# A change to a kernel

A Trainium2 kernel in raw Bass. Each change is traced through the code before it is run; then its result is given, and at the end why.

## The inputs

From the reference program:

~~~python
kernel_name = 'mk_perceiver_d1_seqx_r4_dd0b7d'
~~~

The reference program's inputs, by name, type and shape:

~~~text
x: float32 [16, 64, 256]
ctx_1024: float32 [16, 1601, 256]
L0_xattn_Wq: float32 [256, 512]
L0_xattn_Wk: float32 [256, 512]
L0_xattn_Wv: float32 [256, 512]
L0_xattn_Wo: float32 [512, 256]
L0_xattn_bo: float32 [256]
L0_attn_Wq: float32 [256, 256]
L0_attn_bq: float32 [256]
L0_attn_Wk: float32 [256, 256]
L0_attn_bk: float32 [256]
L0_attn_Wv: float32 [256, 256]
L0_attn_bv: float32 [256]
L0_attn_Wo: float32 [256, 256]
L0_attn_bo: float32 [256]
L0_ffn_w_gate: float32 [1024, 256]
L0_ffn_w_up: float32 [1024, 256]
L0_ffn_w_down: float32 [256, 1024]
~~~

## The kernel

This version passes the check below. Parts that the changes do not touch are left out, as marked.

~~~python
from contextlib import ExitStack
import concourse.bass as bass
from concourse import mybir
F32 = mybir.dt.float32
F32R = mybir.dt.float32r
BF16 = mybir.dt.bfloat16
ACT = mybir.ActivationFunctionType
ALU = mybir.AluOpType
AX = mybir.AxisListType
P = 128
BANK = 512
ROUND = 1.5 * 2.0 ** 23
MASKED = -1e30
def perceiver_layer(nc, a, out):
    NB, S, D = a["x"].shape
    M = a["ctx_nat"].shape[1]
    HID = a["xWq"].shape[1]
    DH = 64
    NH = HID // DH
    SCALE = DH ** -0.5
    KD = D // P
    NJ = NH // 2
    NQ = NH * S
    NT = -(-M // P)
    LAST = M - (NT - 1) * P
    NC = -(-M // BANK)
    CW = -(-M // (2 * NC)) * 2
    CH = [(c, min(c + CW, M)) for c in range(0, M, CW)]
    GR = [(t, min(t + 4, NT)) for t in range(0, NT, 4)]
    MP = M + M % 2
    ROWS = NB * S
    RT = ROWS // P
    EPS = 1e-5
    NG = len(GR)
    NS = NJ * NC
    AH, AD = 16, D // 16
    HO = P // AD
    F = a["w_gate"].shape[1]
    FT = F // P
    QMAX, QEPS = 127.0, 1e-5
# ... lines 41 to 43 left out
    with ExitStack() as ctx:
        def sb(name, shape, dt=F32):
            return ctx.enter_context(nc.sbuf_tensor(name, shape, dt))
        def sem(name):
            return ctx.enter_context(nc.semaphore(name))
        ps = [ctx.enter_context(nc.psum_tensor(f"bank{i}", [P, BANK], F32)) for i in range(8)]
# ... lines 50 to 70 left out
        qs_hi, qs_lo = (t[:, 1, :, :].rearrange("p k (m b r) -> p (k m) b r", m=2, b=2) for t in (acc_hi, acc_lo))
        prob = sb("prob", [P, 2, NJ, M])
        pt_hi = sb("pt_hi", [P, 2, NQ], F32R)
        pt_lo = sb("pt_lo", [P, 2, NQ], F32R)
        cmax = sb("cmax", [P, 2, NJ, NC])
        nmax = sb("nmax", [P, 2, NJ])
        rsum = sb("rsum", [P, 2, NJ])
        rinv = sb("rinv", [P, 2, NJ])
        stats = sb("stats", [P, RT, 6])
        mv = sb("mv", [P, RT, 2])
        veps = sb("veps", [P, RT])
        rstd = sb("rstd", [P, RT])
        nhalf = sb("nhalf", [P, RT])
        prob1 = prob[:, 1, :, :].rearrange("p j m -> p (j m)")
        def xn(r):
            return prob1[:, r * D:(r + 1) * D]
# ... lines 87 to 89 left out
        PW = 2 * P
# ... lines 91 to 103 left out
        hid_k = sb("hid_k", [P, 3])
        prob0 = prob[:, 0, :, :].rearrange("p j m -> p (j m)")
        w_raw = [prob0[:, n * KD * F:(n + 1) * KD * F] for n in range(3)]
        sq_raw = raw_t[:, :, :, :].rearrange("p a k n -> p a (k n)")
        ct_hi_f = ct_hi[:, :, :].rearrange("p k m -> p (k m)")
        ct_lo_f = ct_lo[:, :, :].rearrange("p k m -> p (k m)")
        def parts_at(m, n):
            return tuple(f[:, m:m + n * D].rearrange("p (k d) -> p k d", k=n) for f in (ct_hi_f, ct_lo_f))
        WO1, (AQ, AK, AV, AO) = parts_at(0, NJ), (parts_at(NJ * D + i * KD * D, KD) for i in range(4))
        both = prob[:, :, :, :].rearrange("p t j m -> p t (j m)")
        x_a = both[:, :, 0:D]
        q_sb = both[:, 0, D:D + KD * PW].rearrange("p (t o r) -> p t o r", t=2, o=KD)
# ... lines 116 to 134 left out
        def pair_parts(at, n, w):
            return tuple(f[:, at:at + n * w].rearrange("p (k r) -> p k r", k=n) for f in (cn_hi_f, cn_lo_f))
# ... lines 137 to 140 left out
        VC = 4 * AD + 2
# ... lines 142 to 155 left out
        (amax, aclip, ainv, ascale, a2, c_h, hmax, hraw, habs, hinv, hscale, out_k) = (
            sb(name, [P, 2]) for name in ("amax", "aclip", "ainv", "ascale", "a2", "c_h", "hmax", "hraw", "habs", "hinv",
                                          "hscale", "out_k"))
        wkT = prob[:, 0, 1, 0:NJ * D].rearrange("p (k n) -> p k n", k=NJ)
        wv = prob[:, 0, 2, 0:KD * HID].rearrange("p (k n) -> p k n", k=KD)
        ld_x = [sem(f"ld_x{h}") for h in range(2)]
        ld_wq = sem("ld_wq")
# ... lines 163 to 187 left out
        exp_ok = sem("exp_ok")
        rinv_ok = sem("rinv_ok")
        prob_ok = sem("prob_ok")
        turn_ok = sem("turn_ok")
        pt_hi_ok = sem("pt_hi_ok")
# ... lines 193 to 201 left out
        T = {name: sem("t_" + name) for name in (
            "heads_hi", "heads_lo", "y1", "x1", "stats1", "mv1", "var1", "rstd1", "xn1", "xt", "xt_hi", "xt_lo",
            "k_ps", "q_ps", "v_ps", "k_sb", "q_sb", "k_act", "k_dve", "v_sb", "score", "smax", "shifted", "exp",
            "turned", "turned_out", "pv", "rinv", "o", "ot", "ot_hi", "ot_lo", "y2", "bias",
            "x2", "kept", "stats2", "mv2", "var2", "rstd2", "xn2", "amax", "aclip", "ainv", "ascale",
            "xround", "xq", "xqt", "xqt_out", "gate", "up", "relu", "relu2", "hid", "hmax", "a2", "c", "hraw", "habs",
# ... lines 208 to 228 left out
        def is_last(p):
            return isinstance(p, int) and p == RT // 2 - 1
        ACT_HEADS = 5
        keys = k_sb.rearrange("p t o (b s) -> p t (o b) s", b=2)
        PAIRS = NB // 2
        def q_bank(h, j):
            return score_ps[0] if h == 1 and j == 0 else misc_ps[j % 2]
        def starts(b):
            return isinstance(b, int) and b == 0
        NG_Q = 2 * KD
        FOLD_AT = 6
        pair_ps = [b[:, :].rearrange("p (j b r) -> p j b r", j=2, b=2) for b in misc_ps]
        block = ctx.enter_context(nc.Block())
        def cols(t):
            return P if t < NT - 1 else LAST
        def group(n):
            return (n % 2, n // 2) if n < 2 * NC else (n // NC, n % NC)
        def slot(par, t):
            return (NT * par + t) % 2
        @block.sync
        def _(sp):
            def load_t(b, c):
                lo, hi = CH[c]
                sp.dma_start(raw_t[:, c % 2, :, 0:hi - lo],
                             a["ctx_t"][b, :, lo:hi].rearrange("(k p) m -> p k m", p=P)).then_inc(ld_t[c % 2], 16)
            def load_n(b, g):
                lo, hi = GR[g]
                if hi < NT:
                    sp.dma_start(raw_n[:, g % 2, :, :],
                                 a["ctx_nat"][b, lo * P:hi * P, :].rearrange("(t p) d -> p t d", p=P)
                                 ).then_inc(ld_n[g % 2], 16)
                else:
                    sp.dma_start(raw_n[0:LAST, g % 2, 0, :], a["ctx_nat"][b, lo * P:M, :]).then_inc(ld_n[g % 2], 16)
            def batch(b, more_t, more_n):
                if more_t:
                    for c in (0, 1):
# ... lines 265 to 267 left out
                load_n(b, 3)
                if more_n:
                    for g in (0, 1):
                        sp.wait_ge(n_lo_ok, b * NG + 3 + g)
                        load_n(b + 1, g)
                if more_t:
                    for c in (2, 3):
                        sp.wait_ge(t_lo_ok, b * NC + (2 * NC - 1 + c))
                        load_t(b + 2, c)
                if more_n:
                    sp.wait_ge(n_lo_ok, b * NG + NG + 1)
                    load_n(b + 1, 2)
# ... lines 280 to 301 left out
            def load_square(n, slot_, names):
                k = 4 // len(names)
                for m, name in enumerate(names):
                    sp.dma_start(sq_raw[:, slot_, m * k * D:(m + 1) * k * D].rearrange("p (k n) -> p k n", k=k),
                                 a[name].rearrange("(k p) n -> p k n", p=P)).then_inc(ld_sq[n], 16)
# ... lines 307 to 338 left out
            def split_t(b, c):
                lo, hi = CH[c]
                pool.wait_ge(t_hi_ok, b * NC + c + 1)
                pool.tensor_tensor(ct_lo[:, :, lo:hi], raw_t[:, c % 2, :, 0:hi - lo],
                                   ct_hi[:, :, lo:hi].bitcast(F32), ALU.subtract).then_inc(t_lo_ok, 1)
            def split_n(b, g):
                lo, hi = GR[g]
                n = cols(hi - 1)
                pool.wait_ge(n_hi_ok, b * NG + g + 1)
                pool.tensor_tensor(cn_lo[0:n, lo:hi, :], raw_n[0:n, g % 2, 0:hi - lo, :],
                                   cn_hi[0:n, lo:hi, :].bitcast(F32), ALU.subtract).then_inc(n_lo_ok, 1)
# ... lines 350 to 387 left out
                               ALU.add).then_inc(bo_ok, 1)
            for c in range(NC):
                split_t(1, c)
            batch(0, 0, False, True)
            with pool.Fori(0, PAIRS - 2) as i:
                batch(i * 2 + 1, i, False, True)
                batch(i * 2 + 2, i + 1, True, True)
            batch(NB - 3, PAIRS - 2, False, True)
            batch(NB - 2, PAIRS - 1, False, False)
            def split_square(n, slot_):
                pool.wait_ge(sq_hi_ok, n + 1)
                pool.tensor_tensor(ct_lo_f[:, n * 4 * D:(n + 1) * 4 * D], sq_raw[:, slot_, :],
                                   ct_hi_f[:, n * 4 * D:(n + 1) * 4 * D].bitcast(F32), ALU.subtract
                                   ).then_inc(sq_lo_ok, 1)
            split_square(0, 0)
            split_n(NB - 1, 1)
            split_square(1, 1)
            split_n(NB - 1, 2)
            split_n(NB - 1, 3)
            pool.wait_ge(n_lo_ok, NB * NG)
            pool.memset(raw_n_f[:, 0:2 * FT * VC], 0.0).then_inc(zero_v, 1)
            pool.wait_ge(zero_v, 1)
            for h in range(2):
                pool.memset(v_blk[h * S:(h + 1) * S, :, :, 4 * AD + h:4 * AD + h + 1], 1.0).then_inc(zero_v, 1)
            pool.wait_ge(zero_v, 3)
            split_square(2, 0)
            pool.wait_ge(ld_bo2, 16)
            def rstd_of(n, stage, p):
                pool.wait_ge(T["var" + stage], p + 1)
                pool.tensor_tensor(rstd_p[:, n, :], var_p[:, n, :], nhalf[:, 0:2], ALU.pow).then_inc(T["rstd" + stage], 1)
            def keep_x(p):
                pool.tensor_copy(xs[:, bass.ds(p * 2, 2), :], x_f).then_inc(T["kept"], 1)
            def add_bias(p):
                pool.wait_ge(T["xn1"], p * 2 + 2)
                if not starts(p):
                    pool.wait_ge(T["xn2"], p * 2)
                    pool.wait_ge(T["kept"], p)
                pool.tensor_tensor(x_f, x_a, bo2_bc.unsqueeze(1).broadcast_to([P, 2, D]), ALU.add
                                   ).then_inc(T["bias"], 1)
            rstd_of(0, "1", 0)
            pool.wait_ge(wq8_ok, 2)
            add_bias(0)
            with pool.Fori(0, RT // 2 - 1) as i:
                rstd_of(0, "1", i + 1)
                rstd_of(1, "2", i)
                keep_x(i)
                add_bias(i + 1)
            rstd_of(1, "2", RT // 2 - 1)
            keep_x(RT // 2 - 1)
        @block.scalar
        def _(act):
            def split_t(b, c, scored):
                lo, hi = CH[c]
                if scored:
                    act.wait_ge(score_ok, b * NS + (c + 1 - NC))
                act.wait_ge(ld_t[c % 2], (b * 2 + (c // 2 + 1)) * 16)
                act.activation(ct_hi[:, :, lo:hi], raw_t[:, c % 2, :, 0:hi - lo], ACT.Copy).then_inc(t_hi_ok, 1)
            def split_n(b, g, read):
                lo, hi = GR[g]
                n = cols(hi - 1)
                if read:
                    act.wait_ge(pv_ok, b * NT + (hi - NT))
                act.wait_ge(ld_n[g % 2], (b * 2 + (g // 2 + 1)) * 16)
                act.activation(cn_hi[0:n, lo:hi, :], raw_n[0:n, g % 2, 0:hi - lo, :], ACT.Copy).then_inc(n_hi_ok, 1)
            def exps(b, par, j):
                act.wait_ge(nmax_ok, b * 3 + max(j, 1))
                act.activation(prob[:, par, j, :], prob[:, par, j, :], ACT.Exp, bias=nmax[:, par, j:j + 1],
                               scale=1.0, accum_out=rsum[:, par, j:j + 1]).then_inc(exp_ok, 1)
            def split_qp(pair, g):
                m, k = g // KD, g % KD
                act.wait_ge(qp_ok, pair * NG_Q + (g + 1))
                act.activation(qp_hi[:, :, k, 2 * m * P:2 * (m + 1) * P].rearrange("p b (j r) -> p j b r", j=2),
                               pair_ps[g % 2], ACT.Copy).then_inc(qp_hi_ok, 1)
            def split_acc(b, par):
                act.wait_ge(pv_ok, b * NT + NT)
                for k in range(KD):
                    act.activation(acc_hi[:, par, k, :], acc_ps[par][k][:, :], ACT.Copy).then_inc(acc_hi_ok, 1)
            def split_p(b, par, t):
                s, n = slot(par, t), cols(t)
                act.wait_ge(turn_ok, b * NT + (t + 1))
                act.activation(pt_hi[0:n, s, :], turn_ps[s][0:n, :], ACT.Copy).then_inc(pt_hi_ok, 1)
            def heads_in(p):
                act.activation(h_in[0], heads[:, :, bass.ds(p * PW, PW)], ACT.Copy).then_inc(T["heads_hi"], 1)
            def split_square(n, slot_):
                act.wait_ge(ld_sq[n], 16 if n == 0 else 32)
                act.activation(ct_hi_f[:, n * 4 * D:(n + 1) * 4 * D], sq_raw[:, slot_, :], ACT.Copy).then_inc(sq_hi_ok, 1)
            def batch(b, par, pair, fold, more_t, more_n=True):
                for t in range(NT):
                    if t < NT - 1:
                        split_p(b, par, t + 1)
                    elif more_n:
                        split_p(b + 1, 1 - par, 0)
                    if t == 0 and not starts(b):
                        split_acc(b - 1, 1 - par)
                    if t in (1, 3):
                        split_n(b, (t + 1) // 2, False)
                    if t == 5:
                        split_n(b, 3, False)
                    if more_n and t in (4, 5, 6, 8):
                        exps(b + 1, 1 - par, min(t - 4, 3))
                    if fold and FOLD_AT < t <= FOLD_AT + NG_Q:
                        split_qp(pair + 1, t - FOLD_AT - 1)
                    if more_t and t == 7:
                        split_t(b + 2, 0, True)
                        split_t(b + 2, 1, True)
                    if more_n and t == 9:
                        split_n(b + 1, 0, True)
                    if more_t and t in (11, 12):
                        split_t(b + 2, t - 9, True)
                    if not more_n and t == 6:
                        heads_in(0)
                    if not more_n and t == 11:
                        split_square(2, 0)
            def take_rows(h):
                for r in range(h * RT // 2, (h + 1) * RT // 2):
                    act.wait_ge(xt_ok, r + 1)
                    act.activation(xnT[:, :, r * P:(r + 1) * P],
                                   turn_ps[r % 2][:, 0:D].rearrange("p (k q) -> p k q", k=KD), ACT.Copy
                                   ).then_inc(xt_out, 1)
            take_rows(0)
            split_t(0, 0, False)
            split_t(0, 1, False)
            def take_q(h, js):
                for j in js:
                    act.wait_ge(q_ok, h * NJ + j + 1)
                    act.activation(heads[:, j, h * BANK:(h + 1) * BANK], q_bank(h, j)[:, :], ACT.Copy).then_inc(q_out, 1)
            take_q(0, range(NJ))
            split_qp(0, 0)
            split_qp(0, 1)
            take_rows(1)
            take_q(1, (0,))
            split_qp(0, 2)
            split_qp(0, 3)
            split_t(0, 2, False)
            split_t(0, 3, False)
            split_n(0, 0, False)
            exps(0, 0, 0)
            exps(0, 0, 1)
            split_t(1, 0, True)
            split_t(1, 1, True)
            exps(0, 0, 2)
            take_q(1, (1,))
            exps(0, 0, 3)
            take_q(1, (2, 3))
            split_p(0, 0, 0)
            split_t(1, 2, True)
            split_t(1, 3, True)
            batch(0, 0, 0, True, True)
            with act.Fori(0, PAIRS - 2) as i:
                batch(i * 2 + 1, 1, i, False, True)
                batch(i * 2 + 2, 0, i + 1, True, True)
            batch(NB - 3, 1, PAIRS - 2, False, True)
            batch(NB - 2, 0, PAIRS - 1, False, False)
            split_square(0, 0)
            split_square(1, 1)
            batch(NB - 1, 1, PAIRS - 1, False, False, False)
            def round_weights(n):
                act.wait_ge(wscale_ok, 1)
                act.activation(w_raw[n], w_raw[n], ACT.Copy, bias=ROUND, scale=w_scale[:, n:n + 1]).then_inc(wround_ok, 1)
            round_weights(0)
            split_acc(NB - 1, 1)
            round_weights(1)
            act.wait_ge(ld_b, 48)
            act.activation(bias_q[:, :], bias_qkv[:, 0, :], ACT.Copy, scale=AD ** -0.5).then_inc(biasq_ok, 1)
            act.wait_ge(biasq_ok, 1)
            def split_x(p):
                act.wait_ge(T["xt"], p + 1)
                act.activation(xT[0], a_ps[2][:, :].rearrange("p (k r) -> p k r", k=KD), ACT.Copy).then_inc(T["xt_hi"], 1)
            def take_qk(p):
                for name, o_sb_, bank, bias, scale in (("k", k_sb, 0, bias_qkv[:, 1, :], 1.0),
                                                       ("q", q_sb, 2, bias_q[:, :], AD ** -0.5)):
                    act.wait_ge(T[name + "_ps"], p + 1)
                    for o in range(KD):
                        act.activation(o_sb_[:, :, o, :], a_ps[bank][:, o * PW:(o + 1) * PW].rearrange("p (t r) -> p t r", t=2),
                                       ACT.Identity, bias=bias[:, o:o + 1], scale=scale).then_inc(T[name + "_sb"], 1)
                    if name == "k":
                        act.wait_ge(T["k_sb"], p * 2 + 2)
                        for h in range(ACT_HEADS):
                            act.activation(k_blk[:, :, :, h, :], keys, ACT.Copy, scale=own[:, h:h + 1]
                                           ).then_inc(T["k_act"], 1)
            def take_gate(p):
                for t in range(2):
                    act.wait_ge(T["gate"], p * 2 + (t + 1))
                    for o in range(2):
                        act.activation(relu[:, t, o * BANK:(o + 1) * BANK], f_ps[2 * t + o][:, :], ACT.Relu
                                       ).then_inc(T["relu"], 1)
            def square_gate(p):
                for t in range(2):
                    act.wait_ge(T["relu"], p * 4 + (2 * t + 2))
                    act.activation(relu[:, t, :], relu[:, t, :], ACT.Square).then_inc(T["relu2"], 1)
            def exp_turn(p):
                for t in range(2):
                    act.wait_ge(T["shifted"], p * 4 + (2 * t + 2))
                    act.activation(soft[:, t, :, :], soft[:, t, :, :], ACT.Exp).then_inc(T["exp"], 1)
                for t in range(2):
                    act.wait_ge(T["turned"], p * 2 + (t + 1))
                    for o in range(2):
                        act.activation(pT[:, t, 4 * o:4 * o + 4, :],
                                       a_ps[2 * t + o][:, :].rearrange("p (g r) -> p g r", g=4), ACT.Copy
                                       ).then_inc(T["turned_out"], 1)
            def round_hidden(p):
                act.wait_ge(T["hscale"], p + 1)
                for t in range(2):
                    act.activation(hid[:, t, :], hid[:, t, :], ACT.Copy, bias=ROUND, scale=hscale[:, t:t + 1]
                                   ).then_inc(T["hround"], 1)
            def split_o(p):
                act.wait_ge(T["ot"], p + 1)
                for k in range(KD):
                    act.activation(oT[0][:, k, :], a_ps[1][:, k * PW:(k + 1) * PW], ACT.Identity,
                                   bias=bias_qkv[:, 2, k:k + 1], scale=1.0).then_inc(T["ot_hi"], 1)
            def take_hq(p):
                for t in range(2):
                    act.wait_ge(T["ht"], p * 2 + (t + 1))
                    act.activation(hqT[:, t, :], f_ps[2 * t][:, :].bitcast(BF16), ACT.Copy).then_inc(T["ht_out"], 1)
            def step(pa, pf):
                if pa is not None:
                    split_x(pa)
                    if pf is None:
                        round_weights(2)
                    take_qk(pa)
                if pa is not None and not is_last(pa):
                    heads_in(pa + 1)
                if pf is not None:
                    take_gate(pf)
                    square_gate(pf)
                if pa is not None:
                    exp_turn(pa)
                if pa is not None:
                    split_o(pa)
                if pf is not None:
                    round_hidden(pf)
                    take_hq(pf)
            step(0, None)
            with act.Fori(0, RT // 2 - 2) as i:
                step(i + 1, i)
            step(RT // 2 - 1, RT // 2 - 2)
            step(None, RT // 2 - 1)
        @block.vector
        def _(dve):
            def take_scores(b, par, n):
                j, c = group(n)
                lo, hi = CH[c]
                dve.wait_ge(score_ok, b * NS + (n + 1))
                dve.tensor_scalar(prob[:, par, j, lo:hi], score_ps[n % 2][:, 0:hi - lo], SCALE, None,
                                  ALU.mult, ALU.max, accum_out=cmax[:, par, j, c:c + 1]).then_inc(score_out, 1)
            def row_max(b, par, j):
                lo = 0 if j == 1 else j
                dve.wait_ge(score_out, b * NS + (j + 1) * NC)
                dve.tensor_reduce(nmax[:, par, lo:j + 1], cmax[:, par, lo:j + 1, :],
                                  AX.X, ALU.max, negate=True).then_inc(nmax_ok, 1)
            def normalise(b, par, j):
                dve.wait_ge(exp_ok, b * NJ + (j + 1))
                dve.reciprocal(rinv[:, par, j:j + 1], rsum[:, par, j:j + 1]).then_inc(rinv_ok, 1)
                dve.wait_ge(rinv_ok, b * NJ + (j + 1))
                dve.tensor_scalar(prob[:, par, j, :], prob[:, par, j, :], rinv[:, par, j:j + 1], None,
                                  ALU.mult).then_inc(prob_ok, 1)
            def split_p(b, par, t):
                s, n = slot(par, t), cols(t)
                dve.wait_ge(pt_hi_ok, b * NT + (t + 1))
                dve.tensor_tensor(pt_lo[0:n, s, :], turn_ps[s][0:n, :], pt_hi[0:n, s, :].bitcast(F32),
                                  ALU.subtract).then_inc(pt_lo_ok, 1)
            def place_q(pair, m):
                tiles_ = slice(2 * m, 2 * m + 2)
                dve.wait_ge(zero_q, 2 if starts(pair) else pair * 2)
                parts = []
                for h in range(2):
                    rows = slice(h * DH, (h + 1) * DH)
                    q = heads[rows, tiles_, bass.ds(pair * 2 * S, 2 * S)].rearrange("p j (b q) -> p j b q", b=2)
                    here = slice(h * S, (h + 1) * S)
                    parts.append((2 * m + h + 1, q, qs_hi[rows, tiles_, :, here], qs_lo[rows, tiles_, :, here]))
                for n, q, hi, lo in parts:
                    dve.tensor_scalar(hi, q, 1.0, None, ALU.mult).then_inc(qs_hi_ok, 1)
                for n, q, hi, lo in parts:
                    dve.wait_ge(qs_hi_ok, pair * 4 + n)
                    dve.tensor_tensor(lo, q, hi.bitcast(F32), ALU.subtract).then_inc(qs_ok, 1)
            def split_qp(pair, g):
                m, k = g // KD, g % KD
                hi, lo = (q[:, :, k, 2 * m * P:2 * (m + 1) * P].rearrange("p b (j r) -> p j b r", j=2)
                          for q in (qp_hi, qp_lo))
                dve.wait_ge(qp_hi_ok, pair * NG_Q + (g + 1))
                dve.tensor_tensor(lo, pair_ps[g % 2], hi.bitcast(F32), ALU.subtract).then_inc(qp_lo_ok, 1)
            def split_acc(b, par):
                for k in range(KD):
                    dve.wait_ge(acc_hi_ok, b * KD + (k + 1))
                    dve.tensor_tensor(acc_lo[:, par, k, :], acc_ps[par][k][:, :], acc_hi[:, par, k, :].bitcast(F32),
                                      ALU.subtract).then_inc(acc_lo_ok, 1)
            def take_heads(pair):
                for m in range(2):
                    dve.wait_ge(ot_ok, pair * 2 + (m + 1))
                    for h in range(2):
                        rows = slice(h * DH, (h + 1) * DH)
                        dve.tensor_scalar(heads[rows, 2 * m:2 * m + 2, bass.ds(pair * 2 * S, 2 * S)]
                                          .rearrange("p j (b q) -> p j b q", b=2),
                                          pair_ps[m][rows, :, :, h * S:(h + 1) * S], 1.0, None,
                                          ALU.mult).then_inc(heads_ok, 1)
            def heads_in(p):
                src = heads[:, :, bass.ds(p * PW, PW)]
                dve.wait_ge(T["heads_hi"], p + 1)
                dve.tensor_tensor(h_in[1], src, h_in[0].bitcast(F32), ALU.subtract).then_inc(T["heads_lo"], 1)
            W_SUM_AT = {2: (0, 0), 3: (0, 1), 4: (1, 0), 5: (1, 1), 7: (2, 0), 8: (2, 1)}
            def batch(b, par, pair, fold, after, more_n=True):
                for t in range(NT):
                    if t < NT - 1:
                        split_p(b, par, t + 1)
                    elif more_n:
                        split_p(b + 1, 1 - par, 0)
                    if t == 0 and not starts(b):
                        split_acc(b - 1, 1 - par)
                    if after and t == 2:
                        take_heads(pair - 1)
                    if fold and t == 5:
                        place_q(pair + 1, 0)
                        place_q(pair + 1, 1)
                    if fold and FOLD_AT < t <= FOLD_AT + NG_Q:
                        split_qp(pair + 1, t - FOLD_AT - 1)
                    if more_n:
                        for n in (2 * t, 2 * t + 1):
                            if n < NS:
                                take_scores(b + 1, 1 - par, n)
                        if t in (3, 5, 7):
                            row_max(b + 1, 1 - par, (t - 1) // 2)
                        if t in (5, 6, 7, 9):
                            normalise(b + 1, 1 - par, min(t - 5, 3))
                    else:
                        if t == 6:
                            heads_in(0)
                        if t in W_SUM_AT:
                            n, half = W_SUM_AT[t]
                            dve.wait_ge(ld_f[n], 16)
                            dve.tensor_reduce(w_abs[:, n, half:half + 1], w_raw[n][:, half * F:(half + 1) * F], AX.X,
                                              ALU.add, apply_absolute_value=True).then_inc(wabs_ok, 1)
                        if t == 11:
                            dve.wait_ge(wsum_ok, 1)
                            dve.tensor_reduce(w_sum[:, :], score_ps[1][:, 0:6].rearrange("p (n h) -> p n h", h=2),
                                              AX.X, ALU.add).then_inc(wtotal_ok, 1)
                            dve.wait_ge(wtotal_ok, 1)
                            dve.tensor_scalar(w_mean[:, :], w_sum[:, :], 1.0 / (D * F), QEPS, ALU.mult, ALU.max
                                              ).then_inc(wmean_ok, 1)
                            dve.wait_ge(wmean_ok, 1)
                            dve.reciprocal(w_scale[:, :], w_mean[:, :]).then_inc(wscale_ok, 1)
            HR = RT // 2
            for h in range(2):
                rs = range(h * HR, (h + 1) * HR)
                dve.wait_ge(ld_x[h], 16)
                for r in rs:
                    dve.bn_stats(stats[:, r, :], xs[:, r, :]).then_inc(ln_v, 1)
                for r in rs:
                    dve.wait_ge(ln_v, h * (2 * HR + 1) + (r - h * HR + 1))
                    dve.bn_aggr(mv[:, r, :], stats[:, r, :]).then_inc(ln_v, 1)
                dve.wait_ge(ln_v, h * (2 * HR + 1) + 2 * HR)
                dve.tensor_scalar(veps[:, h * HR:(h + 1) * HR], mv[:, h * HR:(h + 1) * HR, 1], EPS, None, ALU.add
                                  ).then_inc(ln_v, 1)
            for h in range(2):
                dve.wait_ge(ln_p, h + 1)
                for r in range(h * HR, (h + 1) * HR):
                    dve.tensor_scalar(xn(r), xs[:, r, :], mv[:, r, 0:1], rstd[:, r:r + 1],
                                      ALU.subtract, ALU.mult).then_inc(xn_ok, 1)
            dve.wait_ge(ld_w, 48)
            for i, (w, hi, lo) in enumerate(((wkT, wk_hi, wk_lo), (wv, wv_hi, wv_lo))):
                dve.tensor_copy(hi[:, :, :], w).then_inc(w_hi_ok, 1)
                dve.wait_ge(w_hi_ok, i + 1)
                dve.tensor_tensor(lo[:, :, :], w, hi[:, :, :].bitcast(F32), ALU.subtract).then_inc(w_lo_ok, 1)
            for m in range(2):
                dve.wait_ge(q_out, 2 * m + 2)
                place_q(0, m)
            for g in range(NG_Q):
                split_qp(0, g)
            dve.wait_ge(ident_ok, 2)
            dve.tensor_copy(ident16[:, :], ident[:, :]).then_inc(ident_ok, 1)
            dve.wait_ge(w_lo_ok, 2)
            for n in range(NS):
                take_scores(0, 0, n)
                if n % NC == NC - 1 and n > NC:
                    row_max(0, 0, n // NC)
                if n in (NS - 3, NS - 2):
                    normalise(0, 0, n - (NS - 3))
            normalise(0, 0, 2)
            normalise(0, 0, 3)
            dve.wait_ge(q_out, 2 * NJ)
            dve.wait_ge(bo_ok, 1)
            split_p(0, 0, 0)
            batch(0, 0, 0, True, False)
            with dve.Fori(0, PAIRS - 2) as i:
                batch(i * 2 + 1, 1, i, False, False)
                batch(i * 2 + 2, 0, i + 1, True, True)
            batch(NB - 3, 1, PAIRS - 2, False, False)
            batch(NB - 2, 0, PAIRS - 1, False, True)
            batch(NB - 1, 1, PAIRS - 1, False, False, False)
            def weights_q(n):
                dve.wait_ge(wround_ok, n + 1)
                dve.tensor_scalar(w_q8[n], w_raw[n].rearrange("p (n c) -> p n c", n=NJ), ROUND - 1.0, ROUND, ALU.max, ALU.subtract).then_inc(wclip_ok, 1)
                dve.wait_ge(wclip_ok, n + 1)
                dve.tensor_scalar(w_q8[n], w_q8[n], 1.0, None, ALU.min).then_inc(wq8_ok, 1)
            def statistics(n, stage, p, x):
                for t in range(2):
                    dve.wait_ge(T["x" + stage], p * 2 + (t + 1))
                    dve.bn_stats(stats_p[:, n, t, :], x[:, t, :]).then_inc(T["stats" + stage], 1)
                for t in range(2):
                    dve.wait_ge(T["stats" + stage], p * 2 + (t + 1))
                    dve.memset(spare[:, n * 2 + t:n * 2 + t + 1], 0.0)
                    dve.bn_aggr(mv_p[:, n, t, :], stats_p[:, n, t, :]).then_inc(T["mv" + stage], 1)
                dve.wait_ge(T["mv" + stage], p * 2 + 2)
                dve.tensor_scalar(var_p[:, n, :], mv_p[:, n, :, 1], EPS, None, ALU.add).then_inc(T["var" + stage], 1)
            def normalise_rows(n, stage, p, x, xn_):
                dve.wait_ge(T["rstd" + stage], p + 1)
                for t in range(2):
                    dve.tensor_scalar(xn_[:, t, :], x[:, t, :], mv_p[:, n, t, 0:1], rstd_p[:, n, t:t + 1],
                                      ALU.subtract, ALU.mult).then_inc(T["xn" + stage], 1)
            def add_cross(p, banks=a_ps):
                if not starts(p):
                    dve.wait_ge(T["bias"], p)
                for t in range(2):
                    dve.wait_ge(T["y1"], p * 2 + (t + 1))
                    dve.tensor_tensor(x_a[:, t, :].unsqueeze(1), banks[2 * t][:, 0:D].unsqueeze(1),
                                      xs[:, bass.ds(p * 2 + t, 1), :], ALU.add).then_inc(T["x1"], 1)
            def split_x(p):
                dve.wait_ge(T["xt_hi"], p + 1)
                dve.tensor_tensor(xT[1], a_ps[2][:, :].rearrange("p (k r) -> p k r", k=KD), xT[0].bitcast(F32),
                                  ALU.subtract).then_inc(T["xt_lo"], 1)
            def take_k(p):
                dve.wait_ge(T["k_sb"], p * 2 + 2)
                for h in range(ACT_HEADS, HO):
                    dve.tensor_scalar(k_blk[:, :, :, h, :], keys, own[:, h:h + 1], None, ALU.mult).then_inc(T["k_dve"], 1)
            def take_v(p):
                for t in range(2):
                    dve.wait_ge(T["v_ps"], p * 2 + (t + 1))
                    for b in range(2):
                        for h in range(2):
                            dve.tensor_scalar(
                                v_blk[h * S:(h + 1) * S, t, :, (2 * b + h) * AD:(2 * b + h + 1) * AD],
                                a_ps[2 * t + 1][b * S:(b + 1) * S, 0:D].rearrange("p (g h d) -> p g h d", h=2, d=AD)[:, :, h, :],
                                1.0, None, ALU.mult).then_inc(T["v_sb"], 1)
            def take_scores_a(p):
                for t in range(2):
                    dve.wait_ge(T["score"], p * 2 + (t + 1))
                    for o in range(2):
                        dve.tensor_reduce(nmax_a[:, t, o * HO:(o + 1) * HO],
                                          a_ps[2 * t + o][:, :].rearrange("p (h k) -> p h k", h=HO),
                                          AX.X, ALU.max, negate=True).then_inc(T["smax"], 1)
                    for o in range(2):
                        dve.wait_ge(T["smax"], p * 4 + (2 * t + o + 1))
                        dve.tensor_tensor(soft[:, t, o * HO:(o + 1) * HO, :],
                                          a_ps[2 * t + o][:, :].rearrange("p (h k) -> p h k", h=HO),
                                          nmax_a[:, t, o * HO:(o + 1) * HO].unsqueeze(2).broadcast_to([P, HO, S]),
                                          ALU.add).then_inc(T["shifted"], 1)
            def take_outputs(p):
                for t in range(2):
                    dve.wait_ge(T["pv"], p * 2 + (t + 1))
                    for o in range(2):
                        sums = a_ps[2 * t + o][:, 0:4 * VC].rearrange("p (g c) -> p g c", c=VC)
                        dve.reciprocal(rinv_a[:, t, o * HO:(o + 1) * HO].rearrange("p (g h) -> p g h", h=2),
                                       sums[:, :, 4 * AD:VC]).then_inc(T["rinv"], 1)
                    for o in range(2):
                        dve.wait_ge(T["rinv"], p * 4 + (2 * t + o + 1))
                        for b in range(2):
                            rows = slice(b * S, (b + 1) * S)
                            sums = a_ps[2 * t + o][rows, 0:4 * VC].rearrange("p (g c) -> p g c", c=VC)
                            dve.tensor_tensor(
                                o_sb[rows, t, o * P:(o + 1) * P].rearrange("p (g h d) -> p g h d", h=2, d=AD),
                                sums[:, :, 2 * b * AD:2 * (b + 1) * AD].rearrange("p g (h d) -> p g h d", h=2),
                                rinv_a[rows, t, o * HO:(o + 1) * HO].rearrange("p (g h) -> p g h", h=2).unsqueeze(3)
                                .broadcast_to([S, 4, 2, AD]), ALU.mult).then_inc(T["o"], 1)
            def split_o(p):
                dve.wait_ge(T["ot_hi"], p * 2 + 2)
                for k in range(KD):
                    dve.scalar_tensor_tensor(out=oT[1][:, k, :], in0=a_ps[1][:, k * PW:(k + 1) * PW],
                                             scalar=bias_qkv[:, 2, k:k + 1], in1=oT[0][:, k, :].bitcast(F32),
                                             op0=ALU.add, op1=ALU.subtract).then_inc(T["ot_lo"], 1)
            def add_attention(p):
                dve.wait_ge(T["bias"], p + 1)
                for t in range(2):
                    dve.wait_ge(T["y2"], p * 2 + (t + 1))
                    dve.tensor_tensor(x_f[:, t, :], a_ps[3 - 2 * t][:, 0:D], x_f[:, t, :], ALU.add).then_inc(T["x2"], 1)
            def take_xq(p):
                for t in range(2):
                    dve.wait_ge(T["xqt"], p * 2 + (t + 1))
                    dve.tensor_scalar(xqT[:, t, :], f_ps[2 * t + 1][:, :].bitcast(BF16)[:, 0:D], 1.0, None, ALU.mult
                                      ).then_inc(T["xqt_out"], 1)
            def quantise_x(p):
# ... lines 867 to 874 left out
                dve.wait_ge(T["ainv"], p + 1)
                dve.tensor_scalar(ascale[:, :], ainv[:, :], QMAX, None, ALU.mult).then_inc(T["ascale"], 1)
                dve.wait_ge(T["ascale"], p + 1)
                for t in range(2):
                    dve.tensor_scalar(xn_f[:, t, :], xn_f[:, t, :], ascale[:, t:t + 1], ROUND, ALU.mult, ALU.add
                                      ).then_inc(T["xround"], 1)
                for t in range(2):
                    dve.wait_ge(T["xround"], p * 2 + (t + 1))
                    dve.tensor_scalar(xq[:, t, :], xn_f[:, t, :], ROUND, None, ALU.subtract).then_inc(T["xq"], 1)
            def scale_of_hidden(p):
                dve.tensor_tensor(a2[:, :], aclip[:, :], aclip[:, :], ALU.mult).then_inc(T["a2"], 1)
                dve.wait_ge(T["a2"], p + 1)
                dve.scalar_tensor_tensor(out=c_h[:, :], in0=a2[:, :], scalar=hid_k[:, 1:2], in1=aclip[:, :],
                                         op0=ALU.mult, op1=ALU.mult).then_inc(T["c"], 1)
            def hidden(p):
                for t in range(2):
                    dve.wait_ge(T["relu2"], p * 2 + (t + 1))
                    dve.wait_ge(T["up"], p * 2 + (t + 1))
                    for o in range(2):
                        here = slice(o * BANK, (o + 1) * BANK)
                        dve.tensor_tensor(hid[:, t, here], f_ps[2 * t + o][:, :], relu[:, t, here], ALU.mult
                                          ).then_inc(T["hid"], 1)
                for t in range(2):
                    dve.wait_ge(T["hid"], p * 4 + (2 * t + 2))
                    dve.tensor_reduce(hmax[:, t:t + 1], hid[:, t, :], AX.X, ALU.max, apply_absolute_value=True
                                      ).then_inc(T["hmax"], 1)
            def hidden_scales(p):
                dve.wait_ge(T["hmax"], p * 2 + 2)
                dve.wait_ge(T["c"], p + 1)
                dve.tensor_tensor(hraw[:, :], hmax[:, :], c_h[:, :], ALU.mult).then_inc(T["hraw"], 1)
                dve.wait_ge(T["hraw"], p + 1)
                dve.tensor_scalar(habs[:, :], hraw[:, :], QEPS, None, ALU.max).then_inc(T["habs"], 1)
                dve.wait_ge(T["habs"], p + 1)
                dve.reciprocal(hinv[:, :], habs[:, :]).then_inc(T["hinv"], 1)
                dve.wait_ge(T["hinv"], p + 1)
                dve.scalar_tensor_tensor(out=hscale[:, :], in0=hinv[:, :], scalar=QMAX, in1=c_h[:, :],
                                         op0=ALU.mult, op1=ALU.mult).then_inc(T["hscale"], 1)
                dve.tensor_scalar(out_k[:, :], habs[:, :], hid_k[:, 2:3], None, ALU.mult).then_inc(T["out_k"], 1)
            def quantise_hidden(p):
                for t in range(2):
                    dve.wait_ge(T["hround"], p * 2 + (t + 1))
                    dve.tensor_scalar(hq[:, t, :], hid[:, t, :], ROUND, None, ALU.subtract).then_inc(T["hq"], 1)
            def add_ffn(p):
                dve.wait_ge(T["out_k"], p + 1)
                dve.wait_ge(T["kept"], p + 1)
                for t in range(2):
                    dve.wait_ge(T["y3"], p * 2 + (t + 1))
                    dve.scalar_tensor_tensor(out=xs[:, bass.ds(p * 2 + t, 1), :], in0=f_ps[2 * t + 1][:, 0:D].unsqueeze(1),
                                             scalar=out_k[:, t:t + 1], in1=xs[:, bass.ds(p * 2 + t, 1), :],
                                             op0=ALU.mult, op1=ALU.add).then_inc(T["x3"], 1)
            def step(pa, pf):
                if pf is not None:
# ... lines 927 to 977 left out
            dve.scalar_tensor_tensor(out=hid_k[:, 0:1], in0=w_mean[:, 0:1], scalar=QMAX ** -3, in1=w_mean[:, 0:1],
                                     op0=ALU.mult, op1=ALU.mult).then_inc(hidk_ok, 1)
            dve.wait_ge(hidk_ok, 1)
            dve.tensor_tensor(hid_k[:, 1:2], hid_k[:, 0:1], w_mean[:, 1:2], ALU.mult).then_inc(hidk_ok, 1)
            dve.tensor_scalar(hid_k[:, 2:3], w_mean[:, 2:3], 1.0 / QMAX, None, ALU.mult).then_inc(hidk_ok, 1)
            dve.wait_ge(hidk_ok, 3)
            dve.wait_ge(masks_ok, 6)
# ... lines 985 to 994 left out
        def _(pe):
            def fold_q(pair, g):
                m, k = g // KD, g % KD
                if k == 0:
                    pe.wait_ge(qs_ok, pair * 4 + (2 * m + 2))
                if g >= 2:
                    pe.wait_ge(qp_lo_ok, pair * NG_Q + (g - 1))
                for j in (2 * m, 2 * m + 1):
                    for i, (w, q) in enumerate(((wk_hi, qs_hi), (wk_hi, qs_lo), (wk_lo, qs_hi))):
                        last = pe.matmul(pair_ps[g % 2][:, j % 2, :, :], w[:, j, k * P:(k + 1) * P], q[:, j, :, :],
                                         start=(j == 2 * m and i == 0), stop=(i == 2), skip_group_check=True)
                last.then_inc(qp_ok, 1)
            def scores(b, par, pair, n, first):
# ... lines 1008 to 1014 left out
                if not (first and n < 2):
                    pe.wait_ge(score_out, b * NS + (n - 1))
                o = score_ps[n % 2][:, 0:w]
                parts = ((qp_hi, ct_hi), (qp_hi, ct_lo), (qp_lo, ct_hi))
# ... lines 1019 to 1023 left out
            def turn(b, par, t):
                s, n = slot(par, t), cols(t)
                if t == 0:
                    pe.wait_ge(prob_ok, b * NJ + NJ)
                for j in range(NJ):
                    last = pe.transpose(turn_ps[s][0:n, j * P:(j + 1) * P], prob[:, par, j, t * P:t * P + n],
                                        ident[:, :])
                last.then_inc(turn_ok, 1)
# ... lines 1032 to 1044 left out
            def head_outputs(pair):
                pe.wait_ge(acc_lo_ok, pair * 2 * KD + 2 * KD)
                for j in range(NJ):
                    for i, (w, s) in enumerate(((wv_hi, acc_hi), (wv_hi, acc_lo), (wv_lo, acc_hi))):
                        for k in range(KD):
                            last = pe.matmul(pair_ps[j // 2][:, j % 2, :, :], w[:, k, j * P:(j + 1) * P],
                                             s[:, :, k, j * P:(j + 1) * P], start=(j % 2 == 0 and i == 0 and k == 0),
                                             stop=(i == 2 and k == KD - 1), skip_group_check=True)
                    if j % 2 == 1:
                        last.then_inc(ot_ok, 1)
            def batch(b, par, pair, fold, after, more_n=True):
                for t in range(NT):
                    if t < NT - 1:
                        turn(b, par, t + 1)
                    elif more_n:
                        turn(b + 1, 1 - par, 0)
                    if t == 0 and par == 1 and more_n:
                        pe.wait_ge(qp_lo_ok, pair * NG_Q + 2 * NG_Q)
                    if t == 0 and not more_n:
                        pe.wait_ge(heads_ok, pair * 4)
                    if t == 0 and after:
                        pe.wait_ge(acc_lo_ok, pair * 2 * KD - KD)
                    pv(b, par, t)
                    if more_n and 2 * t < NS:
                        for n in (2 * t, 2 * t + 1):
                            scores(b + 1, 1 - par, pair + par, n, False)
                    if after and t == 1:
                        head_outputs(pair - 1)
                    if fold and FOLD_AT <= t < FOLD_AT + NG_Q:
                        if after and t == FOLD_AT:
                            pe.wait_ge(heads_ok, pair * 4)
                        fold_q(pair + 1, t - FOLD_AT)
                    if not more_n and t == 10:
                        pe.wait_ge(wabs_ok, 6)
                        pe.wait_ge(masks_ok, 3)
# ... lines 1080 to 1082 left out
            def turn_rows(h):
                for r in range(h * RT // 2, (h + 1) * RT // 2):
                    pe.wait_ge(xn_ok, r + 1)
                    if r >= 2:
                        pe.wait_ge(xt_out, r - 1)
                    for k in range(KD):
                        last = pe.transpose(turn_ps[r % 2][:, k * P:(k + 1) * P], xn(r)[:, k * P:(k + 1) * P],
                                            ident[:, :])
                    last.then_inc(xt_ok, 1)
            def project_q(h, js):
                pe.wait_ge(xt_out, (h + 1) * RT // 2)
                for j in js:
                    if h == 0 and j >= 2 or j == 3:
                        pe.wait_ge(q_out, h * NJ + (j - 1))
                    for k in range(KD):
                        last = pe.matmul(q_bank(h, j)[:, :], wq[:, k, j * P:(j + 1) * P],
                                         xnT[:, k, h * BANK:(h + 1) * BANK], start=(k == 0), stop=(k == KD - 1))
                    last.then_inc(q_ok, 1)
# ... lines 1101 to 1112 left out
            pe.wait_ge(pads_ok, 3)
            for n in range(NS):
                scores(0, 0, 0, n, True)
            project_q(1, (1, 2, 3))
# ... lines 1117 to 1124 left out
            def project(o, moving, weights, nk, cols_):
                mh, ml = moving
                wh, wl = weights
                for i, (m, w) in enumerate(((mh, wh), (mh, wl), (ml, wh))):
                    for k in range(nk):
                        last = pe.matmul(o, m[:, k, cols_], w[:, k, :], start=(i == 0 and k == 0),
                                         stop=(i == 2 and k == nk - 1), skip_group_check=True)
                return last
            def of_tile(t):
                return slice(t * P, (t + 1) * P)
            def cross_out(p, banks=a_ps):
                pe.wait_ge(T["heads_lo"], p + 1)
                for t in range(2):
                    project(banks[2 * t][:, 0:D], h_in, WO1, NJ, of_tile(t)).then_inc(T["y1"], 1)
            def turn_x(p):
                pe.wait_ge(T["xn1"], p * 2 + 2)
                for t in range(2):
                    for k in range(KD):
                        last = pe.transpose(a_ps[2][:, k * PW + t * P:k * PW + (t + 1) * P],
                                            xn_a[:, t, k * P:(k + 1) * P], ident[:, :])
                last.then_inc(T["xt"], 1)
# ... lines 1146 to 1162 left out
            def turn_xq(p):
                for t in range(2):
                    pe.wait_ge(T["xq"], p * 2 + (t + 1))
                    for k in range(KD):
                        last = pe.transpose(f_ps[2 * t + 1][:, :].bitcast(BF16)[:, k * P:(k + 1) * P],
                                            xq[:, t, k * P:(k + 1) * P], ident16[:, :])
                    last.then_inc(T["xqt"], 1)
            def inner(p, m, name, ts=(0, 1)):
                for t in ts:
                    if m == 0:
                        pe.wait_ge(T["xqt_out"], p * 2 + (t + 1))
                    else:
                        pe.wait_ge(T["relu"], p * 4 + (2 * t + 2))
                    for o in range(2):
                        for k in range(KD):
                            last = pe.matmul(f_ps[2 * t + o][:, :], xqT[:, t, k * P:(k + 1) * P],
                                             w_q8[m][:, 2 * k + o, :], start=(k == 0), stop=(k == KD - 1))
                    last.then_inc(T[name], 1)
# ... lines 1181 to 1196 left out
            def turn_soft(p, ts):
                for t in ts:
                    pe.wait_ge(T["exp"], p * 2 + (t + 1))
                    for g in range(FT):
                        last = pe.transpose(a_ps[2 * t + g // 4][:, g % 4 * P:(g % 4 + 1) * P],
                                            soft[:, t, 2 * g:2 * g + 2, :], ident[:, :])
                    last.then_inc(T["turned"], 1)
            def values(p):
                for t in range(2):
                    pe.wait_ge(T["turned_out"], p * 4 + (2 * t + 2))
                    for g in range(FT):
                        last = pe.matmul(a_ps[2 * t + g // 4][:, g % 4 * VC:(g % 4 + 1) * VC], pT[:, t, g, :],
                                         v_blk[:, t, g, :], start=(g % 4 == 0), stop=True, skip_group_check=True)
                    last.then_inc(T["pv"], 1)
            def turn_o(p):
                pe.wait_ge(T["o"], p * 8 + 8)
                for t in range(2):
                    for k in range(KD):
                        last = pe.transpose(a_ps[1][:, k * PW + t * P:k * PW + (t + 1) * P],
                                            o_sb[:, t, k * P:(k + 1) * P], ident[:, :])
                last.then_inc(T["ot"], 1)
            def attention_out(p):
                pe.wait_ge(T["ot_lo"], p * 2 + 2)
                for t in range(2):
                    project(a_ps[3 - 2 * t][:, 0:D], oT, AO, KD, of_tile(t)).then_inc(T["y2"], 1)
            def turn_hq(p):
                for t in range(2):
                    pe.wait_ge(T["hq"], p * 2 + (t + 1))
                    for g in range(FT):
                        last = pe.transpose(f_ps[2 * t][:, :].bitcast(BF16)[:, g * P:(g + 1) * P],
                                            hq[:, t, g * P:(g + 1) * P], ident16[:, :])
                    last.then_inc(T["ht"], 1)
            def ffn_out(p):
                for t in range(2):
                    pe.wait_ge(T["ht_out"], p * 2 + (t + 1))
                    for g in range(FT):
                        last = pe.matmul(f_ps[2 * t + 1][:, 0:D], hqT[:, t, g * P:(g + 1) * P],
                                         w_q8[2][:, g // 2, g % 2 * D:(g % 2 + 1) * D], start=(g == 0), stop=(g == FT - 1))
                    last.then_inc(T["y3"], 1)
# ... lines 1236 to 1275 left out
def kernel(**inputs):
# ... lines 1277 to 1280 left out
    def arr(name):
        return np.asarray(inputs[name])
# ... lines 1283 to 1305 left out
    for name, value in laid.items():
        value = np.ascontiguousarray(value)
        arrays[f"in_{name}"] = value
        args[name] = nc.dram_tensor(f"in_{name}", value.shape, _mybir.dt.from_np(value.dtype), kind="ExternalInput").ap()
    out = nc.dram_tensor("out", laid["x"].shape, _mybir.dt.float32, kind="ExternalOutput").ap()
# ... lines 1311 to 1313 left out
~~~

## The check

Each version is built for the chip and then run in the instruction-level simulator with its race detector on. The run must end, and the outputs must be finite and agree with the reference within bounds. A version can fail by a data race, a semaphore race, a deadlock, NaN or inf, wrong values, a read of memory that it has not written, or a refusal by the build. The simulator fills memory that was never written with NaN and refuses most reads of bytes that still belong to an earlier tile.

## Change 1, to the kernel above

~~~diff
--- before.py
+++ after.py
@@ -453,6 +453,10 @@
                 act.wait_ge(nmax_ok, b * 3 + max(j, 1))
                 act.activation(prob[:, par, j, :], prob[:, par, j, :], ACT.Exp, bias=nmax[:, par, j:j + 1],
                                scale=1.0, accum_out=rsum[:, par, j:j + 1]).then_inc(exp_ok, 1)
+            def normalise(b, par, j):
+                act.wait_ge(rinv_ok, b * NJ + (j + 1))
+                act.activation(prob[:, par, j, :], prob[:, par, j, :], ACT.Copy, scale=rinv[:, par, j:j + 1]
+                               ).then_inc(prob_ok, 1)
             def split_qp(pair, g):
                 m, k = g // KD, g % KD
                 act.wait_ge(qp_ok, pair * NG_Q + (g + 1))
@@ -487,6 +491,8 @@
                         exps(b + 1, 1 - par, min(t - 4, 3))
                     if fold and FOLD_AT < t <= FOLD_AT + NG_Q:
                         split_qp(pair + 1, t - FOLD_AT - 1)
+                    if more_n and t in (5, 6, 7, 9):
+                        normalise(b + 1, 1 - par, min(t - 5, 3))
                     if more_t and t == 7:
                         split_t(b + 2, 0, True)
                         split_t(b + 2, 1, True)
@@ -525,9 +531,13 @@
             exps(0, 0, 1)
             split_t(1, 0, True)
             split_t(1, 1, True)
+            normalise(0, 0, 0)
+            normalise(0, 0, 1)
             exps(0, 0, 2)
             take_q(1, (1,))
             exps(0, 0, 3)
+            normalise(0, 0, 2)
+            normalise(0, 0, 3)
             take_q(1, (2, 3))
             split_p(0, 0, 0)
             split_t(1, 2, True)
@@ -635,12 +645,9 @@
                 dve.wait_ge(score_out, b * NS + (j + 1) * NC)
                 dve.tensor_reduce(nmax[:, par, lo:j + 1], cmax[:, par, lo:j + 1, :],
                                   AX.X, ALU.max, negate=True).then_inc(nmax_ok, 1)
-            def normalise(b, par, j):
+            def invert(b, par, j):
                 dve.wait_ge(exp_ok, b * NJ + (j + 1))
                 dve.reciprocal(rinv[:, par, j:j + 1], rsum[:, par, j:j + 1]).then_inc(rinv_ok, 1)
-                dve.wait_ge(rinv_ok, b * NJ + (j + 1))
-                dve.tensor_scalar(prob[:, par, j, :], prob[:, par, j, :], rinv[:, par, j:j + 1], None,
-                                  ALU.mult).then_inc(prob_ok, 1)
             def split_p(b, par, t):
                 s, n = slot(par, t), cols(t)
                 dve.wait_ge(pt_hi_ok, b * NT + (t + 1))
@@ -707,7 +714,7 @@
                         if t in (3, 5, 7):
                             row_max(b + 1, 1 - par, (t - 1) // 2)
                         if t in (5, 6, 7, 9):
-                            normalise(b + 1, 1 - par, min(t - 5, 3))
+                            invert(b + 1, 1 - par, min(t - 5, 3))
                     else:
                         if t == 6:
                             heads_in(0)
@@ -760,9 +767,9 @@
                 if n % NC == NC - 1 and n > NC:
                     row_max(0, 0, n // NC)
                 if n in (NS - 3, NS - 2):
-                    normalise(0, 0, n - (NS - 3))
-            normalise(0, 0, 2)
-            normalise(0, 0, 3)
+                    invert(0, 0, n - (NS - 3))
+            invert(0, 0, 2)
+            invert(0, 0, 3)
             dve.wait_ge(q_out, 2 * NJ)
             dve.wait_ge(bo_ok, 1)
             split_p(0, 0, 0)
~~~

### Trace

1. The hunks, in order.
- ScalarE gains `normalise(b, par, j)`. It waits on `rinv_ok`, runs an in-place `ACT.Copy` on `prob[:, par, j, :]` with `scale=rinv[:, par, j:j + 1]`, and increments `prob_ok`.
- ScalarE `batch` calls it for b+1 at t in (5, 6, 7, 9), after `exps` and `split_qp`, before `split_t`.
- The ScalarE prologue gets calls j=0,1 before `exps(0, 0, 2)` and j=2,3 after `exps(0, 0, 3)`.
- VectorE `normalise` becomes `invert`: wait on `exp_ok`, reciprocal, increment of `rinv_ok`. The self-wait and the `tensor_scalar` with its `prob_ok` increment are removed.
- The VectorE calls in `batch` and in the prologue are renamed at the same positions. No buffer is added.

2. Sizes. The printed code has chunk indices 0 to 3, `GR` in fours with a last group of one tile, and `take_q(1, (2, 3))`. That gives NC=4, NT=13, NJ=4, NS=16. `GR` has four groups, so NG=4. With D=256, KD=2 and NG_Q=4. `group(n)` gives j=0/1 alternately for n=0..7, j=2 for 8..11 and j=3 for 12..15.

3. Operand legality. Can ScalarE's Copy take a [P,1] scale? The kernel already uses `ACT.Copy, bias=ROUND, scale=w_scale[:, n:n + 1]` and `scale=own[:, h:h + 1]`. The Trainium skill's ScalarE page describes scale as an immediate or a per-partition pointer operand. `rinv` is F32 in SBUF, written by VectorE's reciprocal. The product is one fp32 multiply, as before, and the result goes back to F32 `prob`. The values are unchanged.

4. Counts. `prob_ok` is now incremented only on ScalarE, and the printed wait is PE's `pe.wait_ge(prob_ok, b * NJ + NJ)`. Batch 0 gets 4 increments in the prologue. Each `batch(b, ..)` with `more_n` gives 4 for b+1, up to `batch(NB - 2)`, which serves NB-1. `batch(NB - 1, ..., False)` calls none. The total is 4·NB, matching the last need of (NB-1)·4+4. `rinv_ok` is incremented by VectorE alone, once per (b, j), and ScalarE waits for b·4+j+1 in the same order. Each wait can be met only by its own increment, since both sequences are serial.

5. Does ScalarE read its own `exps` output too early? `exps` writes `prob[par, j]` and increments `exp_ok`. VectorE's `dve.wait_ge(exp_ok, b * NJ + (j + 1))` precedes the reciprocal, which increments `rinv_ok`. ScalarE's `act.wait_ge(rinv_ok, b * NJ + (j + 1))` therefore comes after completion of exp j, `rsum` included. The read-after-write is ordered by semaphores, and so is the reciprocal's result reaching `rinv`. The dropped self-wait on VectorE served only the removed `tensor_scalar`.

6. Prologue deadlock test.
- ScalarE runs exp 0 and exp 1 on `nmax_ok` >= 1, given at VectorE n=7. `split_t(1, 0, True)` then needs `score_ok` >= 16+1-4 = 13, and `split_t(1, 1, True)` needs 14. PE reaches score n=13 with `score_out` >= 12, and VectorE has drained n=0..11 without ScalarE's newer work.
- `normalise(0, 0, 0)` needs `rinv_ok` >= 1. VectorE gives it after n=13, on `exp_ok` >= 1, already met.
- `normalise(0, 0, 1)` needs 2, given after n=14 on `exp_ok` >= 2. PE's score n=14 needs `score_out` >= 13. It is met.

7. Prologue, second half. Exp 2 needs `nmax_ok` 2 (n=11). `take_q(1, (1,))` needs PE's `project_q(1, (1, 2, 3))`, which follows scores 0..15; n=15 needs `score_out` 14. VectorE takes n=14 before `invert(0, 0, 1)` and n=15 after it. Exp 3 needs `nmax_ok` 3 (n=15). `invert(0, 0, 2)` needs `exp_ok` 3, and `invert(0, 0, 3)` needs 4. Both exps are issued before `normalise(0, 0, 2)`. PE's j=3 projection needs `q_out` >= 6: four plus `take_q(1, (0,))` plus `take_q(1, (1,))`, all before the new waits. VectorE waits for `q_out` 8 only after all inverts. No cycle.

8. Steady batch, fold case. The two streams:
- t=5: ScalarE does `split_p(6)`, exp 1, normalise 0. VectorE does `split_p(6)`, `place_q`, scores 10 and 11, row_max 2, invert 0 on the exp 0 issued at t=4. PE's scores 10 and 11 follow `pv(5)`, whose split came earlier.
- t=6: exp 2 needs row_max 2 from t=5. Normalise 1 needs invert 1 at VectorE t=6, which needs exp 1 from t=5.
- t=7: ScalarE `split_qp` g=0 precedes normalise 2, so VectorE's `split_qp`, scores 14 and 15 and invert 2 can proceed. PE's `fold_q` g=0 was issued at t=6.
- t=8: exp 3 needs row_max 3 from t=7.
- t=9: `split_qp` g=2 precedes normalise 3. PE's `fold_q` g=2 was issued at t=8 and needs `qp_lo_ok` of g=0. VectorE's invert 3 needs exp 3.
- t=12: PE's `turn(b + 1, .., 0)` needs four `prob_ok`, all given by t=9.

9. Could VectorE or PE at t=5, 6, 7 or 9 need something ScalarE issues after its `normalise`? The later items there are `split_t(b + 2, ..)` at t=7 and `split_n(b + 1, 0)` at t=9. These feed b+2 scores and b+1 `pv`, not the current ones. `cn` groups 2 and 3 are split at t=3 and t=5, group 3 before the t=5 normalise. This closes without a cycle. The hidden lines of `scores` and `pv` hold further waits that are not judged.

10. Reuse of `rinv` and `rsum`. VectorE rewrites `rinv[:, par, j]` for b+2 while ScalarE reads it for b: is that ordered now that the reader moved engines? The ScalarE copy increments `prob_ok`. PE's `turn(b, par, 0)` waits for all four before transposing, and its scores for b+2 come later in PE's program order. VectorE's `dve.wait_ge(score_ok, ...)` precedes its b+2 `take_scores` and the later `invert`. PE matmuls complete in program order on the Trainium skill's TensorE page, so the chain closes. It also orders the overwrite of `prob` after ScalarE's write. `rsum` for b+2 is written by an exp issued after ScalarE had waited for the b reciprocal.

11. Other views of `prob`. `w_raw` loads over parity 0 in the tail; their waits are left out. Any gate on PE's turns for batch 14 would inherit `prob_ok`, since every turn of a batch follows that wait. `wkT` and `wv` are read by VectorE before `take_scores(0, 0, 0)`, far ahead of the first ScalarE copy. `xn` in parity 1 is read by PE before batch 1's scores. The last batch has no normalise.

12. Weighing. No fault was found. The riskiest new access is ScalarE's read of `rinv` and `prob` after exp on the same engine. It is closed by `act.wait_ge(rinv_ok, b * NJ + (j + 1))`, behind VectorE's `exp_ok` wait. The next risk, a stall between ScalarE and VectorE, is closed by each exp preceding its invert by an issued step. The forecast is a pass, with some doubt left for the omitted lines.

Verdict before the run: it passes the check (chance of passing: 92 in 100).

### Result

The version passed the check. It also gave the right result on a Trainium2 chip.

## Why change 1 passed

A near version deadlocked:

~~~text
DeadlockException: Deadlock detected!
simulate(): machine quiescent with 59 timeline(s) still parked — deadlock:
  core 0 I-1530: parked on SemWait { wait: SyncWait { sync_type: semaphore, id: 121, ant_name: Some("qp_hi_ok"), wait_mode: sem_ge_imm, wait_value: Some(5), wait_reg: None }, receive_overhead_ns: 7 }
  core 0 I-3174: parked on SemWait { wait: SyncWait { sync_type: semaphore, id: 122, ant_name: Some("qp_lo_ok"), wait_mode: sem_ge_imm, wait_value: Some(5), wait_reg: None }, receive_overhead_ns: 29 }
[cut]
~~~

From that version to this one:

~~~diff
--- before.py
+++ after.py
@@ -490,8 +490,8 @@
                     if more_n and t in (4, 5, 6, 8):
                         exps(b + 1, 1 - par, min(t - 4, 3))
+                    if fold and FOLD_AT < t <= FOLD_AT + NG_Q:
+                        split_qp(pair + 1, t - FOLD_AT - 1)
                     if more_n and t in (5, 6, 7, 9):
                         normalise(b + 1, 1 - par, min(t - 5, 3))
-                    if fold and FOLD_AT < t <= FOLD_AT + NG_Q:
-                        split_qp(pair + 1, t - FOLD_AT - 1)
                     if more_t and t == 7:
                         split_t(b + 2, 0, True)
~~~

The easiest place to break is ScalarE's `batch` at t=7 with `fold` true. `normalise(b + 1, 1 - par, 2)` waits for a reciprocal that VectorE issues only after its own `split_qp` of g=0. That `split_qp` waits for `qp_hi_ok`, which ScalarE's `split_qp` raises. In the passing version `split_qp(pair + 1, t - FOLD_AT - 1)` stands before `normalise`, so the value is supplied first.

The near version swaps the two. In `batch(0, 0, 0, True, True)` at t=7, ScalarE waits in `normalise` for `rinv_ok` 1·4+3 = 7. VectorE waits in `split_qp(1, 0)` for `qp_hi_ok` 1·4+1 = 5, the value in the message, so `invert` for j=2 is never reached. PE's `fold_q` for g=2 waits for `qp_lo_ok` 4+1 = 5, also in the message. I-1530 is likely VectorE's wait and I-3174 likely PE's; the message names no engines, and ScalarE's wait lies in the part cut or not shown.

The deciding rule comes from the code: an engine must issue what another engine needs before it waits on that engine's later result.

The trace in hindsight. The forecast was right. Step 8 decided it: at t=7 "ScalarE `split_qp` g=0 precedes normalise 2". Step 7's "all before the new waits" is false: `take_q(1, (1,))` follows `normalise(0, 0, 0)` and `normalise(0, 0, 1)`. It is harmless, since `rinv_ok` 1 and 2 need no `project_q(1, (1, 2, 3))`. Step 12's "closed by each exp preceding its invert by an issued step" is false as the closure: the near version keeps that placement and deadlocks, so the `split_qp` order is also required. The pass settles the doubts over hidden waits in steps 9 and 11 for the simulator; the stated chip result was also right.

To carry over. When work moves to another engine and adds a wait inside a shared loop trip, list what the awaited engine must do earlier in that trip, and check that the waiting engine has already issued every increment this work needs, in the trips with optional branches such as `fold` too.
